# A change to a kernel

A Trainium2 kernel in raw Bass. Each change is traced through the code before it is run; then its result is given, and at the end why.

## The inputs

From the reference program:

~~~python
kernel_name = 'mk_sandwich_d1_jaxref_r8_db61d0'
~~~

The reference program's inputs, by name, type and shape:

~~~text
L0_attn_x: float32 [16, 256, 128]
L0_attn_ln1_g: float32 [2, 128]
L0_attn_ln1_b: float32 [2, 128]
L0_attn_wq: float32 [2, 128, 128]
L0_attn_bq: float32 [2, 128]
L0_attn_wk: float32 [2, 128, 128]
L0_attn_bk: float32 [2, 128]
L0_attn_wv: float32 [2, 128, 128]
L0_attn_bv: float32 [2, 128]
L0_attn_wo: float32 [2, 128, 128]
L0_attn_bo: float32 [2, 128]
L0_attn_ln2_g: float32 [2, 128]
L0_attn_ln2_b: float32 [2, 128]
L0_attn_w1: float32 [2, 128, 512]
L0_attn_b1: float32 [2, 512]
L0_attn_w2: float32 [2, 512, 128]
L0_attn_b2: float32 [2, 128]
L0_attn_lnf_g: float32 [128]
L0_attn_lnf_b: float32 [128]
L0_ffn_w_router: float32 [128, 32]
L0_ffn_w_gate: float32 [32, 128, 128]
L0_ffn_w_up: float32 [32, 128, 128]
L0_ffn_w_down: float32 [32, 128, 128]
~~~

## The kernel

This version passes the check below. Parts that the changes do not touch are left out, as marked.

~~~python
from contextlib import ExitStack
import numpy as np
import concourse.bass as bass
from concourse import mybir
F32 = mybir.dt.float32
BF16 = mybir.dt.bfloat16
U32 = mybir.dt.uint32
ALU = mybir.AluOpType
ACT = mybir.ActivationFunctionType
AX = mybir.AxisListType
P = 128
NB, T = 16, 256
H, HD = 16, 8
L = 2
FF = 512
NCH = FF // P
E, CAP = 32, 160
NT = NB * T // P
HALF = CAP // 2
# ... lines 20 to 24 left out
ROW_PROD = 64
ROW_ALL = 112
ROW_MAX = 113
# ... lines 28 to 34 stand in the diff
    krows = np.zeros((P, T), np.float32)
    for j in range(N_MASK):
        qrows[ROW_MASK + j, [3 * j, P + 1 + 3 * j]] = 1.0
        krows[ROW_MASK + j] = np.where(q < P, np.where(q > 3 * j, BIG, 0.0), np.where(q > P + 1 + 3 * j, BIG, 0.0))
    qrows[ROW_ALL] = (q % 3 == 0) & (q < P)
    krows[ROW_ALL] = np.where(q >= P, BIG, 0.0)
    krows[ROW_MAX:ROW_MAX + 3] = 1.0
# ... lines 42 to 49 stand in the diff
def item_at(n):
    if n < 0 or n > 2 * NB + 3 or n in (1, 3, 2 * NB, 2 * NB + 2):
# ... lines 52 to 54 left out
class Step:
    def __init__(self, s=None, i=None, c=0):
        def at(d):
            if i is None:
                return item_at(s + d)
# ... lines 60 to 73 stand in the diff
        _build(nc, ctx, ins, out)
def _build(nc, ctx, ins, out):
    def sb(name, shape, dt=F32):
        return ctx.enter_context(nc.sbuf_tensor(name, shape, dt))
# ... lines 78 to 80 left out
    def sem(name):
        if name not in sems:
            sems[name] = ctx.enter_context(nc.semaphore(name))
        return sems[name]
    def due(value):
        return not isinstance(value, int) or value > 0
    def hold(eng, value):
        if value is not None and not isinstance(value, int):
            if eng is nc.vector:
# ... lines 90 to 96 stand in the diff
    XR = sb("x_inner", [P, NT * P])
    qst = [sb(f"q_stack{p}", [P, H, T], BF16) for p in range(2)]
    kst = [sb(f"k_stack{p}", [P, H, T], BF16) for p in range(2)]
    vpad = [sb(f"v_pad{p}", [P, 2, H, 32]) for p in range(2)]
    probs = sb("probs", [P, 8, 2 * T])
    hn = sb("hn", [P, 2, P])
    hT = sb("hT", [P, T])
    qk32 = sb("qk32", [P, 2 * T])
    rest = sb("rest", [P, 2 * T])
    parts = sb("parts", [P, 3, 2 * T], BF16)
# ... lines 107 to 110 left out
    yraw = sb("yraw", [P, 2 * T])
    rden = sb("rden", [P, 2 * H])
    yn = sb("yn", [P, 2 * H, HD])
    yT = sb("yT", [P, T])
# ... lines 115 to 120 stand in the diff
    rs = {k: sb(f"rs_{k}", [P, 2, 2]) for k in bn}
    consts = {k: sb(f"c_{k}", [P, v.shape[1]]) for k, v in constants().items()}
    ident = consts["ident"]
# ... lines 124 to 127 left out
    wq = [sb(f"wq{l}", [P, P]) for l in range(L)]
    wk = [sb(f"wk{l}", [P, P]) for l in range(L)]
    wv = [sb(f"wv{l}", [P, P]) for l in range(L)]
# ... lines 131 to 137 stand in the diff
    wr = sb("wr", [P, E])
    zero = sb("zero", [P, 512])
    scratch = sb("scratch", [P, 5])
    wgate = sb("wgate", [P, E, P])
    wup = sb("wup", [P, E, P])
    wdown = sb("wdown", [P, E, P])
    logits = sb("logits", [P, NT * E])
# ... lines 145 to 161 left out
    sm_ps = [ps(f"sm_ps{i}", [P, 2, T]) for i in range(2)]
    pv_ps = ps("pv_ps", [P, 2 * T])
    mt_ps = ps("mt_ps", [P, 2, 512], BF16)
    ma_ps = ps("ma_ps", [P, 512])
    mb_ps = ps("mb_ps", [P, 512])
    block = ctx.enter_context(nc.Block())
    def x_of(buf, b):
        if isinstance(b, int):
            return buf[:, b * 2 * P:(b + 1) * 2 * P]
        return buf[:, bass.ds(b * (2 * P), 2 * P)]
    def tiles(ap):
        return ap.rearrange("p (t c) -> p t c", t=2)
    def tile_of(buf, b, t):
        if isinstance(b, int):
# ... lines 176 to 189 stand in the diff
        buf = (qst[0], qst[1], kst[0], kst[1])[q]
        return buf[0:HALF, :, :].rearrange("p h t -> p (h t)").bitcast(F32).rearrange("p (n c) -> p n c", c=P)
    def sync_tail(sp):
        sp.wait_ge(sem("scattered"), 16 * NT)
        for q in range(4):
            rows = xbuf_d[q * 8 * CAP:(q + 1) * 8 * CAP, :].rearrange("(n p) c -> p n c", p=HALF)
            sp.dma_start(expert_rows(q), rows).then_inc(sem(f"buf_in{q}"), 16)
        for e in range(E):
            sp.wait_ge(sem("y_out"), e + 1)
            rows = ybuf_d[e * CAP:(e + 1) * CAP, :].rearrange("(n p) c -> p n c", p=HALF)
# ... lines 200 to 209 left out
        pool.wait_ge(sem("xt"), NB)
# ... lines 211 to 273 left out
        link(dve.tensor_reduce(small["rev"][:, :], cd, AX.X, ALU.max))
        dve.tensor_tensor(oh, cd, wide(small["rev"][:, :]), ALU.is_equal).then_inc(sem("onehot"), 1)
# ... lines 276 to 279 left out
        for m, bank in enumerate((ma_ps, mb_ps)):
# ... lines 281 to 287 left out
        for m, bank in enumerate(sm_ps):
# ... lines 289 to 300 left out
        link(dve.tensor_tensor(small["to"][:, :], small["slot"][:, :], consts["dump"][:, :], ALU.subtract))
        link(dve.tensor_tensor(small["to"][:, :], small["to"][:, :], small["taken"][:, :], ALU.mult))
        link(dve.tensor_tensor(slot_in[:, :], small["to"][:, :], consts["dump"][:, :], ALU.add))
# ... lines 304 to 340 left out
        pe.wait_ge(sem("xt"), NB)
        pe.wait_ge(sem("exp"), 16 * 2 * NB)
        pe.wait_ge(sem("maxed"), 16 * 2 * NB)
        pe.wait_ge(sem("ffn_out"), 2 * NB)
# ... lines 345 to 355 left out
                pe.wait_ge(sem("gelu"), 4 * 2 * NB)
# ... lines 357 to 367 left out
        for m, bank in enumerate((ma_ps, mb_ps)):
# ... lines 369 to 402 left out
    def _(sp):
        xv = ins["L0_attn_x"].rearrange("b (t p) c -> p (b t) c", p=P)
        xo = XO[:, :].rearrange("p (n c) -> p n c", c=P)
        sp.dma_start(xo[:, 0:2, :], xv[:, 0:2, :]).then_inc(sem("x_first"), 16)
# ... lines 407 to 438 stand in the diff
            sp.dma_start(w[:, :, :], ins["L0_ffn_w_" + name].rearrange("e h f -> h e f")).then_inc(sem("experts_in"), 16)
        sp.wait_ge(sem("zeroed"), 1)
# ... lines 441 to 443 left out
        sp.dma_start(ybuf_d[DUMP:DUMP + P, :], zero[:, 0:P]).then_inc(sem("dram_zero"), 16)
        def read_stack(item, g):
            hs = slice(8 * g, 8 * g + 8)
            d = parts_d[item.p]
# ... lines 448 to 460 stand in the diff
                         nm_rows[:, g, :]).then_inc(sem(f"max_in{g}"), 16)
        def step(w, _):
            if w.next is not None:
                read_stack(w.next, 1)
            if w.cur is not None:
                max_rows(w.cur, 1)
# ... lines 467 to 479 stand in the diff
                read_stack(w.proj, 0)
        run_steps(sp, step)
        sync_tail(sp)
    @block.gpsimd
    def _(pool):
# ... lines 485 to 495 left out
        pool.wait_ge(sem("scratch"), 1)
        def rstd(key, o, count):
            pool.wait_ge(sem(f"mv_{key}"), count)
            pool.tensor_tensor(rs[key][:, :, 0:1], mv[key][:, :, 1:2], eps_mh[:, :, 0:1], ALU.add).then_inc(sem(f"ve_{key}"), 1)
            pool.wait_ge(sem(f"ve_{key}"), o + 1)
            pool.tensor_tensor(rs[key][:, :, 1:2], rs[key][:, :, 0:1], eps_mh[:, :, 1:2], ALU.pow).then_inc(sem(f"rs_{key}"), 1)
        def normalize(key, o, count, dst, src, done):
            rstd(key, o, count)
            pool.tensor_tensor(dst, src, mv[key][:, :, 0:1].to_broadcast([P, 2, P]), ALU.subtract).then_inc(sem(f"sub_{key}"), 1)
            pool.wait_ge(sem(f"sub_{key}"), o + 1)
            pool.wait_ge(sem(f"rs_{key}"), o + 1)
# ... lines 507 to 521 stand in the diff
                pool.wait_ge(sem("f1_norm"), f + 1)
                pool.tensor_tensor(fin[:, :, :], fin[:, :, :], lnf[:, 0:1, :].to_broadcast([P, 2, P]), ALU.mult).then_inc(sem("f1_g"), 1)
                pool.wait_ge(sem("f1_g"), f + 1)
                pool.tensor_tensor(fin[:, :, :], fin[:, :, :], lnf[:, 1:2, :].to_broadcast([P, 2, P]), ALU.add).then_inc(sem("f1_b"), 1)
            if w.proj is not None:
                o = w.proj.o
                pool.wait_ge(sem("qk32"), o + 1)
# ... lines 529 to 535 stand in the diff
                normalize("f2", f, 2 * f + 2, fin[:, :, :], fin[:, :, :], "f2_norm")
# ... lines 537 to 554 stand in the diff
    def _(dve):
        dve.wait_ge(sem("setup_in"), 16 * N_LOADS)
        dve.tensor_copy(identb[:, :], ident[:, :]).then_inc(sem("dve_const"), 1)
        dve.tensor_copy(trib[:, :], consts["tri"][:, :]).then_inc(sem("dve_const"), 1)
        dve.memset(onesb[:, :], 1.0).then_inc(sem("dve_const"), 1)
        dve.memset(scratch[:, :], 0.0).then_inc(sem("scratch"), 1)
# ... lines 561 to 567 stand in the diff
                    last = dve.tensor_copy(buf[p][0:ROWS, h:h + 4, :],
                                           consts[key][0:ROWS, :].rearrange("p (o t) -> p o t", o=1).to_broadcast([ROWS, 4, T]))
        last.then_inc(sem("stack_const"), 1)
        for l in range(L):
# ... lines 572 to 577 stand in the diff
                src = buf[:, t, :] if b is None else tile_of(buf, b, t)
                dve.bn_stats(bn[key][:, t, :], src).then_inc(sem(f"bn_{key}"), 1)
        def aggregate(key, o):
            dve.wait_ge(sem(f"bn_{key}"), 2 * o + 2)
            hold(dve, o)
            for t in range(2):
                dve.bn_aggr(mv[key][:, t, :], bn[key][:, t, :]).then_inc(sem(f"mv_{key}"), 1)
# ... lines 585 to 587 left out
            dve.wait_ge(sem("maxed"), 16 * item.o + 8 * g + 8)
# ... lines 589 to 599 left out
        def minus_max_rows(item, g):
            c = 2 * item.o + g
            dve.wait_ge(sem("nm_mm"), c + 1)
            if due(16 * item.o):
                dve.wait_ge(sem(f"max_in{g}"), 16 * item.o)
            dve.tensor_copy(nm_rows[:, g, :], mt_ps[0:48, g, 0:P]).then_inc(sem("nm_rows"), 1)
        def step(w, _):
            for j in range(H):
                if w.next is not None:
                    o = w.next.o
                    dve.wait_ge(sem("sm_mm"), 16 * o + j + 1)
# ... lines 611 to 631 stand in the diff
                    src = ma_ps[:, :].rearrange("p (n r) -> p n r", r=32)
                    dve.reciprocal(rden[:, :].rearrange("p (n u) -> p n u", u=2), src[:, :, 16:18]).then_inc(sem("rden"), 1)
                    dve.wait_ge(sem("rden"), a.o + 1)
                    if due(a.o):
                        dve.wait_ge(sem("ynt_mm"), a.o)
                    dve.tensor_tensor(yn[:, :, :].rearrange("p (n u) d -> p n u d", u=2),
# ... lines 638 to 692 stand in the diff
    def _(act):
        def step(w, _):
            for j in range(H):
# ... lines 696 to 707 left out
                    act.activation(yraw[:, :], pv_ps[:, :], ACT.Copy).then_inc(sem("yraw"), 1)
                if j == 1 and w.next is not None:
# ... lines 710 to 714 left out
                    for u in range(2):
                        dst = vpad[c.p][:, :, :, :].rearrange("p t (n u) c -> p t n u c", u=2)[:, :, :, u, 8 * u:8 * u + HD]
# ... lines 717 to 764 stand in the diff
    @block.tensor
    def _(pe):
        pe.wait_ge(sem("setup_in"), 16 * N_LOADS)
# ... lines 768 to 775 stand in the diff
                b = a if masked else 1 - a
                x, y = (kst, qst) if transposed else (qst, kst)
                last = pe.matmul(bank[:, a, b * P:(b + 1) * P], x[item.p][rows, h, a * P:(a + 1) * P],
                                 y[item.p][rows, h, b * P:(b + 1) * P], start=True, stop=True)
            return last
        def weigh(item, q):
            pe.wait_ge(sem("exp"), 16 * item.o + 4 * q + 4)
            if q == 0:
                if due(item.o):
                    pe.wait_ge(sem("yraw"), item.o)
# ... lines 786 to 792 stand in the diff
                                     start=(u == 0 and t == 0), stop=(u == 1 and t == 1),
                                     tile_position=(0, 32 * g), skip_group_check=True)
            last.then_inc(sem("pv_mm"), 1)
        def turn_maxima(item, g):
            c = 2 * item.o + g
            pe.wait_ge(sem("nm_parts"), c + 1)
            if due(c):
# ... lines 800 to 812 stand in the diff
                        pe.wait_ge(sem("v_in"), k.o + 1)
# ... lines 814 to 862 stand in the diff
                        last = pe.transpose(mb_ps[:, t * P:(t + 1) * P], hn[:, t, :], ident[:, :])
# ... lines 864 to 873 stand in the diff
                        last = pe.transpose(ma_ps[:, m * P:(m + 1) * P], yraw[:, n * P:(n + 1) * P], ident[:, :])
                    last.then_inc(sem("yt_mm"), 1)
                if j == 4 and w.proj is not None:
                    c = w.proj
                    pe.wait_ge(sem("hT"), c.o + 1)
                    for side, wt in enumerate((wq, wk)):
                        last = pe.matmul(mb_ps[:, side * T:(side + 1) * T], wt[c.l][:, :], hT[:, :], start=True, stop=True)
# ... lines 881 to 927 stand in the diff
                                 "w1", "b1", "w2", "b2", "lnf_g", "lnf_b")]
# ... lines 929 to 943 left out
~~~

## The check

Each version is built for the chip and then run in the instruction-level simulator with its race detector on. The run must end, and the outputs must be finite and agree with the reference within bounds. A version can fail by a data race, a semaphore race, a deadlock, NaN or inf, wrong values, a read of memory that it has not written, or a refusal by the build. The simulator fills memory that was never written with NaN and refuses most reads of bytes that still belong to an earlier tile.

## Change 1, to the kernel above

~~~diff
--- before.py
+++ after.py
@@ -28,7 +28,7 @@
 ROWS = 116
 BLOCKS = [(0, 0), (0, 1), (0, 2), (1, 0), (1, 1), (2, 0)]
 DUMP = E * CAP
-FIRST_LOOP, LAST_LOOP = 3, 13
+FIRST_LOOP, LAST_LOOP = 4, 13
 def constants():
     q = np.arange(T)
     qrows = np.zeros((P, T), np.float32)
@@ -42,8 +42,10 @@
     ident = np.eye(P, dtype=np.float32)
     tri = np.triu(np.ones((P, P), np.float32))
     rev = np.tile(E - np.arange(E, dtype=np.float32), (P, 1))
+    order = np.arange(P).reshape(2, 2, 4, HD).transpose(0, 2, 1, 3).reshape(-1)
+    perm = np.eye(P, dtype=np.float32)[:, order]
     dump = DUMP + np.arange(NT, dtype=np.float32)[None, :] * P + np.arange(P, dtype=np.float32)[:, None]
-    return {"qrows": qrows, "krows": krows, "ident": ident, "tri": tri, "rev": rev, "dump": dump}
+    return {"qrows": qrows, "krows": krows, "ident": ident, "tri": tri, "rev": rev, "dump": dump, "perm": perm}
 class Item:
     def __init__(self, n, o, b, layer, parity):
         self.n, self.o, self.b, self.l, self.p = n, o, b, layer, parity
@@ -60,14 +62,17 @@
             k = c + d
             b = i + k // 2 if k % 2 == 0 else i + (k - 5) // 2
             return Item(None, 2 * i + (k - 2), b, k % 2, k % 2)
+        self.pre = at(3)
+        self.raw = self.pre if self.pre is not None and self.pre.l == 0 else None
+        self.proj = at(2)
+        self.next = at(1)
         self.cur = at(0)
-        self.next = at(1)
-        self.proj = at(2)
-        raw = at(4)
-        self.raw = raw if raw is not None and raw.l == 0 else None
         self.post = at(-1)
         self.last = at(-2)
-        self.final = self.last if self.last is not None and self.last.l == 1 else None
+        self.old = at(-3)
+        old, oldest = self.old, at(-4)
+        self.final = old if old is not None and old.l == 1 else None
+        self.router = oldest if oldest is not None and oldest.l == 1 else None
 def build(nc, ins, out):
     ctx = ExitStack()
     with ctx:
@@ -90,7 +95,7 @@
                 eng.tensor_copy(scratch[:, 0:1], scratch[:, 1:2])
             else:
                 eng.tensor_tensor(scratch[:, 2:3], scratch[:, 3:4], scratch[:, 4:5], ALU.add)
-    parts_d = [nc.dram_tensor(f"parts_d{p}", (2, 3, HD, H, T), BF16, kind="Internal").ap() for p in range(2)]
+    parts_d = [nc.dram_tensor(f"parts_d{p}", (3, 2, HD, H, T), BF16, kind="Internal").ap() for p in range(2)]
     xbuf_d = nc.dram_tensor("xbuf_d", (DUMP + NB * T, P), F32, kind="Internal").ap()
     ybuf_d = nc.dram_tensor("ybuf_d", (DUMP + P, P), F32, kind="Internal").ap()
     XO = sb("x_outer", [P, NT * P])
@@ -115,6 +120,7 @@
     hn2 = sb("hn2", [P, 2, P])
     h2T = sb("h2T", [P, T])
     gel = sb("gel", [P, NCH, T])
+    w_in = gel[:, :, :].rearrange("p k t -> p (k t)").rearrange("p (n c) -> p n c", c=P)
     fin = sb("fin", [P, 2, P])
     bn = {k: sb(f"bn_{k}", [P, 2, 6]) for k in ("raw", "proj", "post", "f1", "f2", "f3")}
     mv = {k: sb(f"mv_{k}", [P, 2, 2]) for k in bn}
@@ -131,7 +137,7 @@
     wo = [sb(f"wo{l}", [P, P]) for l in range(L)]
     w1 = [sb(f"w1{l}", [P, FF]) for l in range(L)]
     w2 = [sb(f"w2{l}", [P, NCH, P]) for l in range(L)]
-    cols = [sb(f"cols{l}", [P, 7 + NCH]) for l in range(L)]
+    cols = sb("cols", [P, 7 + NCH, L])
     bo_row = [sb(f"bo_row{l}", [P, 2, P]) for l in range(L)]
     b2_row = [sb(f"b2_row{l}", [P, 2, P]) for l in range(L)]
     lnf = sb("lnf", [P, 2, P])
@@ -176,14 +182,14 @@
             return buf[:, (2 * b + t) * P:(2 * b + t + 1) * P]
         return buf[:, bass.ds(b * (2 * P) + t * P, P)]
     def run_steps(eng, step):
-        for s in range(-4, 2 * FIRST_LOOP):
+        for s in range(-3, 2 * FIRST_LOOP):
             step(Step(s), None)
         with eng.Fori(FIRST_LOOP, LAST_LOOP + 1) as i:
             for c in range(2):
                 step(Step(i=i, c=c), (i, c))
-        for s in range(2 * LAST_LOOP + 2, 2 * NB + 6):
+        for s in range(2 * LAST_LOOP + 2, 2 * NB + 8):
             step(Step(s), None)
-    N_LOADS = 6 + L * (4 + 48 + 6 + NCH + 4) + 3
+    N_LOADS = len(consts) + L * (6 + 2 + 1 + 4) + 5 + 3
     def xt_tile(n):
         return XR[:, n * P:(n + 1) * P]
     def expert_rows(q):
@@ -407,32 +413,26 @@
         loads = []
         for k in consts:
             loads.append((consts[k][:, :], ins["const_" + k]))
+        for n, name in ((0, "ln1_g"), (1, "ln1_b"), (4, "ln2_g"), (5, "ln2_b"), (6, "bv")):
+            loads.append((cols[:, n, :].rearrange("p (l o) -> p l o", o=1), ins["L0_attn_" + name].rearrange("l (p o) -> p l o", o=1)))
         for l in range(L):
-            col = lambda name: ins["L0_attn_" + name][l].rearrange("(p o) -> p o", o=1)
             row = lambda name: ins["L0_attn_" + name][l:l + 1, :].to_broadcast([P, P])
-            loads += [(wq[l][:, :], ins["L0_attn_wq"][l]), (wk[l][:, :], ins["L0_attn_wk"][l]),
-                      (w1[l][:, :], ins["L0_attn_w1"][l]),
-                      (w2[l][:, :, :], ins["L0_attn_w2"][l].rearrange("(k p) n -> p k n", p=P))]
-            for s in range(2):
-                for u in range(2):
-                    for g in range(4):
-                        a = 64 * s + 16 * g + 8 * u
-                        c = 64 * s + 32 * u + 8 * g
-                        loads.append((wv[l][:, a:a + HD], ins["L0_attn_wv"][l][:, c:c + HD]))
-                        loads.append((wo[l][a:a + HD, :], ins["L0_attn_wo"][l][c:c + HD, :]))
-                        loads.append((cols[l][a:a + HD, 6:7], col("bv")[c:c + HD, :]))
-            for n, name in enumerate(("ln1_g", "ln1_b", "bq", "bk", "ln2_g", "ln2_b")):
-                loads.append((cols[l][:, n:n + 1], col(name)))
-            for c in range(NCH):
-                loads.append((cols[l][:, 7 + c:8 + c], ins["L0_attn_b1"][l, c * P:(c + 1) * P].rearrange("(p o) -> p o", o=1)))
+            for n, name in ((2, "bq"), (3, "bk")):
+                loads.append((cols[:, n, l:l + 1], ins["L0_attn_" + name][l].rearrange("(h d o) -> d h o", h=H, o=1)))
+            for n, name in enumerate(("wq", "wk", "wv", "wo")):
+                loads.append((w_in[:, 4 * l + n, :], ins["L0_attn_" + name][l]))
+            loads += [(w1[l][:, :], ins["L0_attn_w1"][l]),
+                      (w2[l][:, :, :], ins["L0_attn_w2"][l].rearrange("(k p) n -> p k n", p=P)),
+                      (cols[:, 7:7 + NCH, l:l + 1], ins["L0_attn_b1"][l].rearrange("(k p o) -> p k o", p=P, o=1))]
             for t in range(2):
                 loads.append((bo_row[l][:, t, :], row("bo")))
                 loads.append((b2_row[l][:, t, :], row("b2")))
         loads.append((lnf[:, 0, :], ins["L0_attn_lnf_g"].rearrange("(o c) -> o c", o=1).to_broadcast([P, P])))
         loads.append((lnf[:, 1, :], ins["L0_attn_lnf_b"].rearrange("(o c) -> o c", o=1).to_broadcast([P, P])))
         loads.append((wr[:, :], ins["L0_ffn_w_router"]))
-        for dst, src in loads:
-            sp.dma_start(dst, src).then_inc(sem("setup_in"), 16)
+        with nc.allow_non_contiguous_dma(reason="a vector goes to one element a partition"):
+            for dst, src in loads:
+                sp.dma_start(dst, src).then_inc(sem("setup_in"), 16)
         assert len(loads) == N_LOADS, len(loads)
         sp.dma_start(xo[:, 2:, :], xv[:, 2:, :]).then_inc(sem("x_rest"), 16)
         for w, name in ((wgate, "gate"), (wup, "up"), (wdown, "down")):
@@ -448,13 +448,13 @@
             if due(16 * item.o - 32 + 8 * g + 8):
                 sp.wait_ge(sem("st_mm"), 16 * item.o - 32 + 8 * g + 8)
             sp.wait_ge(sem("stack_const"), 1)
-            sp.wait_ge(sem("parts_out"), 96 * item.o + 96)
-            for n, (a, _) in enumerate(BLOCKS):
-                sp.dma_start(qst[item.p][ROW_PROD + 8 * n:ROW_PROD + 8 * n + 8, hs, :],
-                             d[0, a][:, hs, :]).then_inc(sem(f"stack_in{g}"), 16)
-            for n, m in ((0, 3), (3, 2), (5, 1)):
-                sp.dma_start(kst[item.p][ROW_PROD + 8 * n:ROW_PROD + 8 * (n + m), hs, :],
-                             d[1, 0:m].rearrange("a d h t -> (a d) h t")[:, hs, :]).then_inc(sem(f"stack_in{g}"), 16)
+            sp.wait_ge(sem("parts_out"), 16 * item.o + 16)
+            for n, m, a in ((0, 3, 0), (3, 2, 1), (5, 1, 2)):
+                rows = slice(ROW_PROD + 8 * n, ROW_PROD + 8 * (n + m))
+                q = d[a, 0:1][:, :, hs, :].rearrange("n d h t -> n d (h t)")
+                sp.dma_start(qst[item.p][rows, hs, :], q.to_broadcast([m, HD, 8 * T])).then_inc(sem(f"stack_in{g}"), 16)
+                k = d[0:m, 1][:, :, hs, :].rearrange("n d h t -> n d (h t)")
+                sp.dma_start(kst[item.p][rows, hs, :], k).then_inc(sem(f"stack_in{g}"), 16)
         def max_rows(item, g):
             sp.wait_ge(sem("nm_rows"), 2 * item.o + g + 1)
             sp.dma_start(qst[item.p][ROW_MAX:ROW_MAX + 3, 8 * g:8 * g + 8, :],
@@ -467,13 +467,11 @@
             if w.proj is not None:
                 c = w.proj
                 if isinstance(c.o, int):
-                    if due(144 * (c.o - 1)):
-                        sp.wait_ge(sem("stack_in1"), 144 * (c.o - 1))
+                    if due(96 * (c.o - 1)):
+                        sp.wait_ge(sem("stack_in1"), 96 * (c.o - 1))
                 sp.wait_ge(sem("parts"), c.o + 1)
-                for a in range(3):
-                    for side in range(2):
-                        sp.dma_start(parts_d[c.p][side, a].rearrange("d h t -> h d t"),
-                                     parts[:, a, side * T:(side + 1) * T]).then_inc(sem("parts_out"), 16)
+                sp.dma_start(parts_d[c.p].rearrange("a s d h t -> (d h) (a s) t"),
+                             parts[:, :, :].rearrange("p a (s t) -> p (a s) t", s=2)).then_inc(sem("parts_out"), 16)
             if w.next is not None:
                 max_rows(w.next, 0)
             if w.proj is not None:
@@ -507,15 +505,9 @@
             hold(pool, o)
             pool.tensor_tensor(dst, dst, rs[key][:, :, 1:2].to_broadcast([P, 2, P]), ALU.mult).then_inc(sem(done), 1)
         def step(w, _):
-            if w.proj is not None:
-                o = w.proj.o
-                if due(o):
-                    pool.wait_ge(sem("hn_mm"), o)
-                normalize("proj", o, 2 * o + 2, hn[:, :, :], tiles(x_of(XR, w.proj.b)), "hn")
-            if w.post is not None:
-                a = w.post
-                pool.wait_ge(sem("setup_bo"), L)
-                pool.tensor_tensor(tiles(x_of(XR, a.b)), tiles(x_of(XR, a.b)), bo_row[a.l][:, :, :], ALU.add).then_inc(sem("bo_add"), 1)
+            if w.router is not None:
+                f = w.router.b
+                normalize("f3", f, 2 * f + 2, tiles(x_of(XR, f)), tiles(x_of(XO, f)), "xt")
             if w.final is not None:
                 f = w.final.b
                 normalize("f1", f, 2 * f + 2, fin[:, :, :], tiles(x_of(XR, f)), "f1_norm")
@@ -529,7 +521,12 @@
                 if due(o):
                     pool.wait_ge(sem("part1"), o)
                 pool.tensor_tensor(rest[:, :], qk32[:, :], parts[:, 0, :], ALU.subtract).then_inc(sem("rest"), 1)
-                pool.wait_ge(sem("part1"), o + 1)
+            if w.post is not None:
+                a = w.post
+                pool.wait_ge(sem("setup_bo"), L)
+                pool.tensor_tensor(tiles(x_of(XR, a.b)), tiles(x_of(XR, a.b)), bo_row[a.l][:, :, :], ALU.add).then_inc(sem("bo_add"), 1)
+            if w.proj is not None:
+                pool.wait_ge(sem("part1"), w.proj.o + 1)
                 pool.tensor_tensor(parts[:, 2, :], rest[:, :], parts[:, 1, :], ALU.subtract).then_inc(sem("parts"), 1)
             if w.final is not None:
                 f = w.final.b
@@ -537,18 +534,20 @@
                 pool.wait_ge(sem("f2_norm"), f + 1)
                 hold(pool, f)
                 pool.tensor_tensor(tiles(x_of(XO, f)), tiles(x_of(XO, f)), fin[:, :, :], ALU.add).then_inc(sem("x_attn"), 1)
+            if w.raw is not None:
+                r = w.raw.b
+                normalize("raw", r, 2 * r + 2, tiles(x_of(XR, r)), tiles(x_of(XO, r)), "x_inner")
+            if w.pre is not None:
+                o = w.pre.o
+                if due(o):
+                    pool.wait_ge(sem("hn_mm"), o)
+                normalize("proj", o, 2 * o + 2, hn[:, :, :], tiles(x_of(XR, w.pre.b)), "hn")
             if w.post is not None:
                 a = w.post
                 if due(a.o):
                     pool.wait_ge(sem("hn2_mm"), a.o)
                 normalize("post", a.o, 2 * a.o + 2, hn2[:, :, :], tiles(x_of(XR, a.b)), "hn2")
                 pool.tensor_tensor(tiles(x_of(XR, a.b)), tiles(x_of(XR, a.b)), b2_row[a.l][:, :, :], ALU.add).then_inc(sem("b2_add"), 1)
-            if w.final is not None:
-                f = w.final.b
-                normalize("f3", f, 2 * f + 2, tiles(x_of(XR, f)), tiles(x_of(XO, f)), "xt")
-            if w.raw is not None:
-                r = w.raw.b
-                normalize("raw", r, 2 * r + 2, tiles(x_of(XR, r)), tiles(x_of(XO, r)), "x_inner")
         run_steps(pool, step)
         pool_tail(pool)
     @block.vector
@@ -561,7 +560,15 @@
         dve.memset(nm_parts[:, :, :, :], 0.0).then_inc(sem("scratch"), 1)
         dve.wait_ge(sem("scratch"), 2)
         for l in range(L):
-            dve.tensor_copy(yraw[:, l * P:(l + 1) * P], cols[l][:, 6:7].to_broadcast([P, P])).then_inc(sem("bv_wide"), 1)
+            for n, w in ((0, wq), (1, wk)):
+                dve.tensor_copy(w[l][:, :].rearrange("p (d h) -> p d h", h=H),
+                                w_in[:, 4 * l + n, :].rearrange("p (h d) -> p d h", h=H)).then_inc(sem("w_order"), 1)
+            for s in range(2):
+                half = slice(64 * s, 64 * s + 64)
+                dve.tensor_copy(wv[l][:, half].rearrange("p (g u d) -> p g u d", g=4, u=2),
+                                w_in[:, 4 * l + 2, half].rearrange("p (u g d) -> p g u d", g=4, u=2)).then_inc(sem("w_order"), 1)
+        for l in range(L):
+            dve.tensor_copy(yraw[:, l * P:(l + 1) * P], cols[:, 6, l:l + 1].to_broadcast([P, P])).then_inc(sem("bv_wide"), 1)
         for p in range(2):
             for buf, key in ((qst, "qrows"), (kst, "krows")):
                 for h in range(0, H, 4):
@@ -572,6 +579,9 @@
             dve.wait_ge(sem("bo_mm"), L)
             dve.tensor_tensor(bo_row[l][:, :, :], bo_row[l][:, :, :], ma_ps[:, l * P:(l + 1) * P].rearrange(
                 "p (o c) -> p o c", o=1).to_broadcast([P, 2, P]), ALU.add).then_inc(sem("setup_bo"), 1)
+        for l in range(L):
+            dve.wait_ge(sem("wo_order_mm"), L)
+            dve.tensor_copy(wo[l][:, :], mb_ps[:, l * P:(l + 1) * P]).then_inc(sem("w_order"), 1)
         def stats(key, buf, b):
             hold(dve, b)
             for t in range(2):
@@ -611,21 +621,32 @@
                     dve.tensor_reduce(maxes[w.next.p][:, j, :], sm_ps[j % 2][:, :, :], AX.X, ALU.max).then_inc(sem("maxed"), 1)
                 if j == 0 and w.cur is not None:
                     minus_max(w.cur, 1)
-                if j == 0 and w.proj is not None:
-                    if w.proj.l == 0:
-                        dve.wait_ge(sem("x_inner"), w.proj.b + 1)
-                    if due(w.proj.o):
-                        dve.wait_ge(sem("sub_proj"), w.proj.o)
-                    stats("proj", XR, w.proj.b)
-                if j == 1 and w.proj is not None:
-                    aggregate("proj", w.proj.o)
-                if j == 2 and w.cur is not None:
+                if j == 1 and w.router is not None:
+                    f = w.router.b
+                    dve.wait_ge(sem("x_attn"), f + 1)
+                    if due(f):
+                        dve.wait_ge(sem("sub_f3"), f)
+                    stats("f3", XO, f)
+                    aggregate("f3", f)
+                if j == 1 and w.final is not None:
+                    f = w.final.b
+                    dve.wait_ge(sem("ffn_out"), w.final.o + 1)
+                    if due(f):
+                        dve.wait_ge(sem("sub_f1"), f)
+                    stats("f1", XR, f)
+                    aggregate("f1", f)
+                if j == 3 and w.cur is not None:
                     minus_max_rows(w.cur, 1)
-                if j == 2 and w.last is not None:
-                    e = w.last
-                    dve.wait_ge(sem("w2_mm"), e.o + 1)
-                    dve.wait_ge(sem("b2_add"), e.o + 1)
-                    dve.tensor_tensor(x_of(XR, e.b), ma_ps[:, 0:2 * P], x_of(XR, e.b), ALU.add).then_inc(sem("ffn_out"), 1)
+                if j == 2 and w.raw is not None:
+                    r = w.raw.b
+                    if isinstance(r, int) and r == 0:
+                        dve.wait_ge(sem("x_first"), 16)
+                    elif isinstance(r, int) and r == 1:
+                        dve.wait_ge(sem("x_rest"), 16)
+                    if due(r):
+                        dve.wait_ge(sem("sub_raw"), r)
+                    stats("raw", XO, r)
+                    aggregate("raw", r)
                 if j == 4 and w.post is not None:
                     a = w.post
                     dve.wait_ge(sem("yt_mm"), a.o + 1)
@@ -638,55 +659,44 @@
                                       src[:, :, 0:16].rearrange("p n (u d) -> p n u d", u=2),
                                       rden[:, :].rearrange("p (n u o) -> p n u o", u=2, o=1).to_broadcast([P, H, 2, HD]),
                                       ALU.mult).then_inc(sem("yn"), 1)
-                if j == 5 and w.final is not None:
-                    f = w.final.b
-                    dve.wait_ge(sem("ffn_out"), w.final.o + 1)
-                    if due(f):
-                        dve.wait_ge(sem("sub_f1"), f)
-                    stats("f1", XR, f)
-                    aggregate("f1", f)
-                if j == 6 and w.proj is not None:
+                if j == 7 and w.proj is not None:
                     dve.wait_ge(sem("rest"), w.proj.o + 1)
                     dve.tensor_copy(parts[:, 1, :], rest[:, :]).then_inc(sem("part1"), 1)
                 if j == 8 and w.next is not None:
                     minus_max(w.next, 0)
-                if j == 9 and w.post is not None:
-                    a = w.post
-                    dve.wait_ge(sem("wo_mm"), a.o + 1)
-                    dve.wait_ge(sem("bo_add"), a.o + 1)
-                    dve.tensor_tensor(x_of(XR, a.b), ma_ps[:, 0:2 * P], x_of(XR, a.b), ALU.add).then_inc(sem("attn_out"), 1)
-                    dve.wait_ge(sem("attn_out"), a.o + 1)
-                    if due(a.o):
-                        dve.wait_ge(sem("sub_post"), a.o)
-                    stats("post", XR, a.b)
-                if j == 10 and w.post is not None:
-                    aggregate("post", w.post.o)
-                if j == 10 and w.next is not None:
-                    minus_max_rows(w.next, 0)
-                if j == 11 and w.final is not None:
+                if j == 8 and w.final is not None:
                     f = w.final.b
                     dve.wait_ge(sem("f1_b"), f + 1)
                     if due(f):
                         dve.wait_ge(sem("sub_f2"), f)
                     stats("f2", fin, None)
                     aggregate("f2", f)
-                if j == 15 and w.final is not None:
-                    f = w.final.b
-                    dve.wait_ge(sem("x_attn"), f + 1)
-                    if due(f):
-                        dve.wait_ge(sem("sub_f3"), f)
-                    stats("f3", XO, f)
-                    aggregate("f3", f)
-                if j == 15 and w.raw is not None:
-                    r = w.raw.b
-                    if isinstance(r, int) and r == 0:
-                        dve.wait_ge(sem("x_first"), 16)
-                    elif isinstance(r, int) and r == 1:
-                        dve.wait_ge(sem("x_rest"), 16)
-                    if due(r):
-                        dve.wait_ge(sem("sub_raw"), r)
-                    stats("raw", XO, r)
-                    aggregate("raw", r)
+                if j == 10 and w.next is not None:
+                    minus_max_rows(w.next, 0)
+            if w.last is not None:
+                e = w.last
+                dve.wait_ge(sem("w2_mm"), e.o + 1)
+                dve.wait_ge(sem("b2_add"), e.o + 1)
+                dve.tensor_tensor(x_of(XR, e.b), ma_ps[:, 0:2 * P], x_of(XR, e.b), ALU.add).then_inc(sem("ffn_out"), 1)
+            if w.pre is not None:
+                if w.pre.l == 0:
+                    dve.wait_ge(sem("x_inner"), w.pre.b + 1)
+                elif w.last is not None:
+                    dve.wait_ge(sem("ffn_out"), w.last.o + 1)
+                if due(w.pre.o):
+                    dve.wait_ge(sem("sub_proj"), w.pre.o)
+                stats("proj", XR, w.pre.b)
+                aggregate("proj", w.pre.o)
+            if w.post is not None:
+                a = w.post
+                dve.wait_ge(sem("wo_mm"), a.o + 1)
+                dve.wait_ge(sem("bo_add"), a.o + 1)
+                dve.tensor_tensor(x_of(XR, a.b), ma_ps[:, 0:2 * P], x_of(XR, a.b), ALU.add).then_inc(sem("attn_out"), 1)
+                dve.wait_ge(sem("attn_out"), a.o + 1)
+                if due(a.o):
+                    dve.wait_ge(sem("sub_post"), a.o)
+                stats("post", XR, a.b)
+                aggregate("post", a.o)
         run_steps(dve, step)
         vector_tail(dve)
     @block.scalar
@@ -717,48 +727,48 @@
                         src = ma_ps[:, 0:2 * P].rearrange("p (t n u d) -> p t n u d", t=2, u=2, d=HD)[:, :, :, u, :]
                         last = act.activation(dst, src, ACT.Copy)
                     last.then_inc(sem("v_in"), 1)
-                if j == 3 and w.proj is not None:
+                if j == 2 and w.proj is not None:
                     c = w.proj
                     act.wait_ge(sem("hn_mm"), c.o + 1)
                     if due(c.o):
                         act.wait_ge(sem("v_mm"), c.o)
-                    act.activation(hT[:, :], mb_ps[:, 0:T], ACT.Identity, scale=cols[c.l][:, 0:1],
-                                   bias=cols[c.l][:, 1:2]).then_inc(sem("hT"), 1)
-                if j == 5 and w.proj is not None:
+                    act.activation(hT[:, :], mb_ps[:, 0:T], ACT.Identity, scale=cols[:, 0, c.l:c.l + 1],
+                                   bias=cols[:, 1, c.l:c.l + 1]).then_inc(sem("hT"), 1)
+                if j == 4 and w.proj is not None:
                     c = w.proj
                     act.wait_ge(sem("qk_mm"), c.o + 1)
                     if due(c.o):
                         act.wait_ge(sem("rest"), c.o)
-                    if due(96 * c.o):
-                        act.wait_ge(sem("parts_out"), 96 * c.o)
+                    if due(16 * c.o):
+                        act.wait_ge(sem("parts_out"), 16 * c.o)
                     for side in range(2):
                         half = slice(side * T, (side + 1) * T)
-                        bias = cols[c.l][:, 2 + side:3 + side]
+                        bias = cols[:, 2 + side, c.l:c.l + 1]
                         act.activation(qk32[:, half], mb_ps[:, half], ACT.Identity, bias=bias)
                         last = act.activation(parts[:, 0, half], mb_ps[:, half], ACT.Identity, bias=bias)
                     last.then_inc(sem("qk32"), 1)
-                if j == 7 and w.post is not None:
-                    a = w.post
-                    act.wait_ge(sem("ynt_mm"), a.o + 1)
-                    if due(a.o):
-                        act.wait_ge(sem("wo_mm"), a.o)
-                    act.activation(yT[:, :], mb_ps[:, 0:T], ACT.Copy).then_inc(sem("yT"), 1)
-                if j == 13 and w.post is not None:
-                    a = w.post
+                if j == 6 and w.last is not None:
+                    a = w.last
                     act.wait_ge(sem("hn2_mm"), a.o + 1)
                     if due(2 * a.o):
                         act.wait_ge(sem("u_mm"), 2 * a.o)
-                    act.activation(h2T[:, :], mb_ps[:, 0:T], ACT.Identity, scale=cols[a.l][:, 4:5],
-                                   bias=cols[a.l][:, 5:6]).then_inc(sem("h2T"), 1)
-                if j == 15 and w.post is not None:
-                    a = w.post
+                    act.activation(h2T[:, :], mb_ps[:, 0:T], ACT.Identity, scale=cols[:, 4, a.l:a.l + 1],
+                                   bias=cols[:, 5, a.l:a.l + 1]).then_inc(sem("h2T"), 1)
+                if j == 8 and w.last is not None:
+                    a = w.last
                     if due(a.o):
                         act.wait_ge(sem("w2_mm"), a.o)
                     for c in range(NCH):
                         act.wait_ge(sem("u_mm"), 2 * a.o + 1 + c // 2)
                         src = (ma_ps, mb_ps)[c // 2]
                         act.activation(gel[:, c, :], src[:, (c % 2) * T:(c % 2 + 1) * T], ACT.Gelu,
-                                       bias=cols[a.l][:, 7 + c:8 + c]).then_inc(sem("gelu"), 1)
+                                       bias=cols[:, 7 + c, a.l:a.l + 1]).then_inc(sem("gelu"), 1)
+                if j == 13 and w.post is not None:
+                    a = w.post
+                    act.wait_ge(sem("ynt_mm"), a.o + 1)
+                    if due(a.o):
+                        act.wait_ge(sem("wo_mm"), a.o)
+                    act.activation(yT[:, :], mb_ps[:, 0:T], ACT.Copy).then_inc(sem("yT"), 1)
         act.wait_ge(sem("setup_in"), 16 * N_LOADS)
         run_steps(act, step)
         scalar_tail(act)
@@ -768,8 +778,12 @@
         pe.wait_ge(sem("dve_const"), 3)
         pe.wait_ge(sem("bv_wide"), L)
         for l in range(L):
-            pe.matmul(ma_ps[:, l * P:(l + 1) * P], yraw[:, l * P:(l + 1) * P], wo[l][:, :],
+            pe.matmul(ma_ps[:, l * P:(l + 1) * P], yraw[:, l * P:(l + 1) * P], w_in[:, 4 * l + 3, :],
                       start=True, stop=True).then_inc(sem("bo_mm"), 1)
+            pe.matmul(mb_ps[:, l * P:(l + 1) * P], consts["perm"][:, :], w_in[:, 4 * l + 3, :],
+                      start=True, stop=True).then_inc(sem("wo_order_mm"), 1)
+        pe.wait_ge(sem("setup_bo"), L)
+        pe.wait_ge(sem("w_order"), 5 * L)
         def scores(bank, item, h, maxima, masked, transposed):
             rows = slice(0 if masked else ROW_PROD, ROWS if maxima else ROW_MAX)
             for a in range(2):
@@ -786,7 +800,7 @@
             s, u = q // 2, q % 2
             for t in range(2):
                 for g in range(4):
-                    h = 16 * 0 + 8 * s + 4 * u + g
+                    h = 8 * s + 4 * u + g
                     last = pe.matmul(pv_ps[32 * g:32 * g + 32, s * T:(s + 1) * T],
                                      vpad[item.p][:, t, 8 * s + 2 * g + u, :],
                                      probs[:, h % 8, t * T:(t + 1) * T],
@@ -800,13 +814,21 @@
                 pe.wait_ge(sem("nm_rows"), c)
             pe.transpose(mt_ps[:, g, 0:P], nm_parts[:, g, :, :].rearrange("p a b -> p (a b)"),
                          identb[:, :]).then_inc(sem("nm_mm"), 1)
+        def row_scores(k, h):
+            if h % 8 == 0:
+                if due(96 * (k.o + 1)):
+                    pe.wait_ge(sem(f"stack_in{h // 8}"), 96 * (k.o + 1))
+            if due(16 * k.o + h - 1):
+                pe.wait_ge(sem("maxed"), 16 * k.o + h - 1)
+            scores(sm_ps[h % 2], k, h, False, True, False)
+            scores(sm_ps[h % 2], k, h, False, False, False).then_inc(sem("sm_mm"), 1)
         def step(w, _):
             for j in range(H):
                 if w.cur is not None:
                     k = w.cur
                     if j % 8 == 0:
-                        if due(144 * (k.o + 1)):
-                            pe.wait_ge(sem(f"stack_in{j // 8}"), 144 * (k.o + 1))
+                        if due(96 * (k.o + 1)):
+                            pe.wait_ge(sem(f"stack_in{j // 8}"), 96 * (k.o + 1))
                         if due(16 * (k.o + 1)):
                             pe.wait_ge(sem(f"max_in{j // 8}"), 16 * (k.o + 1))
                     if j == 0:
@@ -814,49 +836,33 @@
                     if due(16 * k.o + j - 1):
                         pe.wait_ge(sem("exp"), 16 * k.o + j - 1)
                     scores(st_ps[j % 2], k, j, True, True, True)
-                if w.next is not None:
-                    k = w.next
-                    if j % 8 == 0:
-                        if due(144 * (k.o + 1)):
-                            pe.wait_ge(sem(f"stack_in{j // 8}"), 144 * (k.o + 1))
-                    if due(16 * k.o + j - 1):
-                        pe.wait_ge(sem("maxed"), 16 * k.o + j - 1)
-                    scores(sm_ps[j % 2], k, j, False, True, False)
-                    scores(sm_ps[j % 2], k, j, False, False, False).then_inc(sem("sm_mm"), 1)
+                if w.next is not None and j <= 10:
+                    row_scores(w.next, j)
                 if w.cur is not None:
                     scores(st_ps[j % 2], w.cur, j, True, False, True).then_inc(sem("st_mm"), 1)
+                if w.next is not None and j in (10, 11, 12):
+                    for h in {10: (11, 12, 13), 11: (14,), 12: (15,)}[j]:
+                        row_scores(w.next, h)
                 if j == 1 and w.post is not None:
                     weigh(w.post, 3)
-                if j == 1 and w.cur is not None:
-                    turn_maxima(w.cur, 1)
                 if j == 1 and w.next is not None:
                     c = w.next
                     if w.last is not None:
-                        pe.wait_ge(sem("gelu"), 4 * w.last.o + 2)
+                        pe.wait_ge(sem("attn_out"), w.last.o + 1)
                     else:
                         if due(c.o):
                             pe.wait_ge(sem("v_in"), c.o)
-                        if w.post is not None and due(w.post.o):
-                            pe.wait_ge(sem("ffn_out"), w.post.o)
+                        if w.old is not None:
+                            pe.wait_ge(sem("ffn_out"), w.old.o + 1)
                     for t in range(2):
                         last = pe.matmul(ma_ps[:, t * P:(t + 1) * P], hT[:, t * P:(t + 1) * P], wv[c.l][:, :],
                                          start=True, stop=True)
                     last.then_inc(sem("v_mm"), 1)
-                if j == 2 and w.last is not None:
-                    e = w.last
-                    if w.next is not None:
-                        pe.wait_ge(sem("v_in"), w.next.o + 1)
-                    pe.wait_ge(sem("gelu"), 4 * e.o + 4)
-                    for t in range(2):
-                        for c in range(NCH):
-                            last = pe.matmul(ma_ps[:, t * P:(t + 1) * P], gel[:, c, t * P:(t + 1) * P],
-                                             w2[e.l][:, c, :], start=(c == 0), stop=(c == NCH - 1))
-                    last.then_inc(sem("w2_mm"), 1)
+                if j == 2 and w.cur is not None:
+                    turn_maxima(w.cur, 1)
                 if j == 2 and w.proj is not None:
                     c = w.proj
-                    if w.last is not None:
-                        pe.wait_ge(sem("gelu"), 4 * w.last.o + 4)
-                    elif due(c.o):
+                    if due(c.o):
                         pe.wait_ge(sem("qk32"), c.o)
                     pe.wait_ge(sem("hn"), c.o + 1)
                     for t in range(2):
@@ -864,10 +870,12 @@
                     last.then_inc(sem("hn_mm"), 1)
                 if j == 3 and w.post is not None:
                     a = w.post
-                    if due(a.o):
-                        pe.wait_ge(sem("ffn_out"), a.o)
-                    if w.last is None and w.next is not None:
+                    if w.next is not None:
                         pe.wait_ge(sem("v_in"), w.next.o + 1)
+                    elif w.last is not None:
+                        pe.wait_ge(sem("attn_out"), w.last.o + 1)
+                    elif w.old is not None:
+                        pe.wait_ge(sem("ffn_out"), w.old.o + 1)
                     pe.wait_ge(sem("yraw"), a.o + 1)
                     for n in range(4):
                         m = 2 * (n % 2) + n // 2
@@ -881,47 +889,63 @@
                     last.then_inc(sem("qk_mm"), 1)
                 if j == 5 and w.cur is not None:
                     weigh(w.cur, 0)
-                if j == 6 and w.post is not None:
-                    a = w.post
+                if j == 6 and w.last is not None:
+                    a = w.last
                     if w.proj is not None:
                         pe.wait_ge(sem("qk32"), w.proj.o + 1)
+                    pe.wait_ge(sem("hn2"), a.o + 1)
+                    for t in range(2):
+                        last = pe.transpose(mb_ps[:, t * P:(t + 1) * P], hn2[:, t, :], ident[:, :])
+                    last.then_inc(sem("hn2_mm"), 1)
+                if j == 8 and w.last is not None:
+                    a = w.last
+                    if w.post is not None:
+                        pe.wait_ge(sem("yn"), w.post.o + 1)
+                    elif w.next is not None:
+                        pe.wait_ge(sem("v_in"), w.next.o + 1)
                     else:
-                        if due(4 * a.o):
-                            pe.wait_ge(sem("gelu"), 4 * a.o)
-                        if w.next is not None:
+                        pe.wait_ge(sem("attn_out"), a.o + 1)
+                    pe.wait_ge(sem("h2T"), a.o + 1)
+                    for m, bank in enumerate((ma_ps, mb_ps)):
+                        for c in range(2):
+                            last = pe.matmul(bank[:, c * T:(c + 1) * T], w1[a.l][:, (2 * m + c) * P:(2 * m + c + 1) * P],
+                                             h2T[:, :], start=True, stop=True)
+                        last.then_inc(sem("u_mm"), 1)
+                if j == 9 and w.cur is not None:
+                    weigh(w.cur, 1)
+                if j == 9 and w.next is not None:
+                    turn_maxima(w.next, 0)
+                if j == 12 and w.last is not None:
+                    e = w.last
+                    pe.wait_ge(sem("gelu"), 4 * e.o + 4)
+                    for t in range(2):
+                        for c in range(NCH):
+                            last = pe.matmul(ma_ps[:, t * P:(t + 1) * P], gel[:, c, t * P:(t + 1) * P],
+                                             w2[e.l][:, c, :], start=(c == 0), stop=(c == NCH - 1))
+                    last.then_inc(sem("w2_mm"), 1)
+                if j == 13 and w.cur is not None:
+                    weigh(w.cur, 2)
+                if j == 13 and w.post is not None:
+                    a = w.post
+                    if w.last is None:
+                        if w.proj is not None:
+                            pe.wait_ge(sem("qk32"), w.proj.o + 1)
+                        elif w.next is not None:
                             pe.wait_ge(sem("qk32"), w.next.o + 1)
                     pe.wait_ge(sem("yn"), a.o + 1)
                     yv = yn[:, :, :].rearrange("p (t m) d -> p t (m d)", t=2)
                     for t in range(2):
                         last = pe.transpose(mb_ps[:, t * P:(t + 1) * P], yv[:, t, :], ident[:, :])
                     last.then_inc(sem("ynt_mm"), 1)
-                if j == 8 and w.post is not None:
+                if j == 15 and w.post is not None:
                     a = w.post
+                    if w.last is not None:
+                        pe.wait_ge(sem("ffn_out"), w.last.o + 1)
                     pe.wait_ge(sem("yT"), a.o + 1)
                     for t in range(2):
                         last = pe.matmul(ma_ps[:, t * P:(t + 1) * P], yT[:, t * P:(t + 1) * P], wo[a.l][:, :],
                                          start=True, stop=True)
                     last.then_inc(sem("wo_mm"), 1)
-                if j == 9 and w.cur is not None:
-                    weigh(w.cur, 1)
-                if j == 9 and w.next is not None:
-                    turn_maxima(w.next, 0)
-                if j == 12 and w.post is not None:
-                    a = w.post
-                    pe.wait_ge(sem("hn2"), a.o + 1)
-                    for t in range(2):
-                        last = pe.transpose(mb_ps[:, t * P:(t + 1) * P], hn2[:, t, :], ident[:, :])
-                    last.then_inc(sem("hn2_mm"), 1)
-                if j == 13 and w.cur is not None:
-                    weigh(w.cur, 2)
-                if j == 14 and w.post is not None:
-                    a = w.post
-                    pe.wait_ge(sem("h2T"), a.o + 1)
-                    for m, bank in enumerate((ma_ps, mb_ps)):
-                        for c in range(2):
-                            last = pe.matmul(bank[:, c * T:(c + 1) * T], w1[a.l][:, (2 * m + c) * P:(2 * m + c + 1) * P],
-                                             h2T[:, :], start=True, stop=True)
-                        last.then_inc(sem("u_mm"), 1)
         run_steps(pe, step)
         tensor_tail(pe)
 _INS = ["L0_attn_" + n for n in ("x", "ln1_g", "ln1_b", "wq", "bq", "wk", "bk", "wv", "bv", "wo", "bo", "ln2_g", "ln2_b",
~~~

### Trace

1. Hunks in order.
- `FIRST_LOOP` 3 to 4.
- New constant `perm`.
- `Step`: adds `pre` (+3), `old` (-3), `router` (-4); `final` moves to -3.
- `parts_d` becomes (3, 2, HD, H, T).
- `w_in` is a view of `gel`; `cols` becomes one tensor.
- Steps run -3..39; `N_LOADS` is rewritten.
- Loads: whole weights go into `w_in`; `bq`, `bk` load as "d h o".
- `read_stack`: 6 DMAs with a broadcast; `parts_out` counts 16, `stack_in` 96 per item.
- Pool: f3, raw, proj, `bo_add` reordered.
- DVE setup: `w_order` copies. DVE step: `ffn_out`, proj stats and `attn_out` move after the `j` loop.
- ACT: `hT` j=2, `qk32` j=4, `h2T` j=6, `gelu` j=8, `yT` j=13.
- PE: setup matmuls into `mb_ps`, `row_scores`, new slots for users of `ma_ps` and `mb_ps`.

2. Counts. Loads: 7 constants + 5 + 2·(2+4+3+4) + 3 = 41; `N_LOADS` = 7 + 2·13 + 8 = 41. `w_order`: 2·(2+2) + 2 = 10 = `5 * L`. `stack_in`: 6 DMAs · 16 = 96. `w_in` has 1024/128 = 8 blocks, highest index 7. All four agree.

3. Items. In the loop, `k` even gives n = 2i+k, b = n/2, o = n-2; `k` odd gives b = (n-5)/2, o = n-2. Valid n are 0, 2, 4..31, 33, 35: 32 items. The body of `item_at` is left out; counting in order gives o(0)=0, o(2)=1, o(31)=29, o(33)=30, o(35)=31. The loop covers s = 8..27, so n runs 4..30, inside the regular range. Step -3 has `pre` = 0; step 39 has `router` = 35.

4. Setup aliasing. `w_in` is read by the DVE `w_order` copies and PE matmuls; its first overwrite is `gelu`, behind `u_mm`, which PE issues after `pe.wait_ge(sem("w_order"), 5 * L)`. That wait needs the `wo` copies, which need `wo_order_mm` = L. Both PSUM banks are released by `setup_bo` and `w_order` before PE steps. Closed by those two waits.

5. Does the later `ffn_out` reach the proj statistics? `pre` n odd has b = (n-5)/2, written by layer-0 item n-5 = s-2 = `last`; `dve.wait_ge(sem("ffn_out"), w.last.o + 1)` sits between them. It does.

6. `ma_ps` in a full step. v (j=1) waits `attn_out` of `last`; yt (j=3) waits `v_in`; u (j=8) waits `yn`; w2 (j=12) waits `gelu` 4e+4; wo (j=15) waits `ffn_out`. DVE's `ffn_out` after its loop needs `w2_mm` (PE j=12) and `maxed` 15, whose `sm_mm` PE issues at j=12 before w2. No cycle, and each writer waits for the previous reader.

7. `mb_ps` in a full step. Writers: hn (j=2), qk (j=4), hn2 (j=6), u (j=8), ynt (j=13). qk waits `hT`; hn2 waits `qk32`; u waits `h2T`; ynt follows the j=12 wait on `gelu` 4e+4. The last access of the step is ACT's `act.activation(yT[:, :], mb_ps[:, 0:T], ACT.Copy)`. Is it done before the next step's hn transpose? PE at j=15 waits `sem("yT"), a.o + 1` whenever `post` exists. Yes.

8. `mb_ps` when `post` is None. Step 2: proj = 4 (o=2), next None, cur = 2, post None, last = 0. PE writes u into `mb_ps`, then waits `gelu` 4 at j=12. The next writer (step 3, j=2) is behind that wait. Step 3: last None, post = 2, proj = 5; ynt waits `qk32` proj.o+1. Step 1: proj None, next = 2, post = 0; ynt waits `qk32` 2. Tail, step 33: proj = 35, last = 31, regular. Step 34: post = 33, last None, proj None, next = 35; waits `qk32` 32. Step 35: last = 33, proj None; hn2 follows step 34's `yT` wait. Step 36: ynt follows step 35's `gelu` wait. Every edge is covered.

9. `ma_ps` edges. Step 2 u: post and next None, waits `attn_out` 1. Step 3 v (next = 4): last None, `old` = 0, waits `ffn_out` 1; yt waits `v_in`; wo follows ynt's `yn` wait. Step 4: v waits `attn_out` 2; post None, so u waits `v_in`. Step 5: post = 4, last None, old = 2, `ffn_out` 2. Step 33: next and post None; u waits `attn_out` 30. Step 34: v waits `ffn_out` of old = 31. Step 36: yt waits `ffn_out` of old = 33. Step 32: post = 31, last = 30, next = 33, regular. Step 31: next None, yt waits `attn_out` of last. No gap.

10. `hT` reuse. ACT j=2 overwrites `hT` after `v_mm` ≥ c.o; the previous item's v matmul is PE j=1 of the same step or earlier, and its qk matmul precedes it in PE order; the Trainium skill, "PSUM — Partial Sum Buffer", states that matmuls complete in program order. Closed.

11. Pool cycle? Pool order: f3 (DVE j=1), f1 (DVE j=1), `rest` (`qk32`, ACT j=4), `parts` (`part1`, DVE j=7), f2 (DVE j=8, needs `f1_b`, already issued), raw (DVE j=2), proj and post (DVE after loop). DVE after the loop waits `x_inner` (pool, earlier), `b2_add` of the previous step, `bo_add`. Next step PE j=2 needs `hn`, which needs DVE proj stats, which need nothing from that next step. Acyclic.

12. `XR` ownership. f3 writes `XR[f]` at step n+4, after `x_attn` → f2 → f1 chain of the previous step. `bo_add` of `post` writes `XR[b]`, last read by pool's proj normalize four steps earlier, whose `sub_proj` pool waited on. `b2_add` follows normalize's `sub_post` wait. `fin` rewrite by f1 of f+1 against the `x_attn` read of f: f1 waits `mv_f1`; DVE waited `x_attn` f+1 for the router one step before. Ordered. `parts[:, 2]` rewrite against the previous DMA read: ACT waits `parts_out` 16·o before `qk32`, which gates `rest` and `part1`.

13. Semaphore sharing. `parts_out` has one DMA per item and the next needs `qk32`, which waited for the former: unambiguous. `stack_in0` for item o+1 is issued at the end of SP step s (as proj) behind `st_mm` of o-1 and `parts`; PE waits 96(o+1) at j=0 of that step, before qk at j=4, which gates `parts`. `stack_in1` for item o+1 waits `st_mm` 16(o-1)+16, issued, in a step with o-1 as `cur` and o as `next`, at PE j=15 after the j=8 wait for item o. Both close.

14. Values. wq columns become (d h), so partition = 16d+h, matching "(d h)" in the store and "d h o" for the bias. q blocks repeat a = 0,0,0,1,1,2, k blocks 0,1,2,0,1,0, as `BLOCKS`. `order[64s+16g+8u+d]` = 64s+32u+8g+d; `perm[k, m]` = 1 at k = order[m], so `perm.T @ wo` gives the old row order. The bo product now uses unpermuted `bv` and `wo` together. Consistent.

15. Builder legality. "(d h)" and "(a s)" are adjacent dims; the q view `d[a, 0:1]` is [1, 8, 2048] with (h t) contiguous, broadcast on the source side, which the Trainium skill, "DMA: Bandwidth & Descriptors", permits. The `bq` load pairs a [128, 1] destination with an [8, 16, 1] source, and the stack loads pair [24, 8, 256] with [3, 8, 2048]: element counts match, dimension shapes differ; whether the builder accepts this the Trainium skill does not say. SBUF grows by 512 bytes per partition for `perm`.

16. Weighing. No certain fault appears in the printed lines. The residual risks, in order met, are a build refusal of the reshaped DMAs and a race on left-out lines. The riskiest new access is PE's j=2 write of `mb_ps` after ACT's `yT` read, closed by `pe.wait_ge(sem("yT"), a.o + 1)`. The forecast is a pass.

Verdict before the run: it passes the check (chance of passing: 57 in 100).

### Result

The version failed with a data race.

~~~text
RaceCondition: Single-core race (core 0)
WRITE(scratch) without proper synchronization with prior op WRITE(scratch) which is DVE instruction #383, but this WRITE is only synchronized with DVE instructions through #382.
Prior Instruction I-2448 : DVE TensorCopy wait:S[bn_f3]>=R[DVE_tmp_2255] out=[dt.float32@scratch_set:[[5, 128], [1, 1]]] in=[dt.float32@scratch_set+1:[[5, 128], [1, 1]]] 
Current Instruction I-2458 : DVE TensorCopy wait:S[sub_raw]>=R[DVE_tmp_2455] out=[dt.float32@scratch_set:[[5, 128], [1, 1]]] in=[dt.float32@scratch_set+1:[[5, 128], [1, 1]]] 
~~~

## Why change 1 failed

Another version passed the same check. Against the failing version:

~~~diff
--- before.py
+++ after.py
@@ -89,12 +89,15 @@
         return sems[name]
     def due(value):
         return not isinstance(value, int) or value > 0
+    n_holds = [0]
     def hold(eng, value):
         if value is not None and not isinstance(value, int):
+            n_holds[0] += 1
+            to = scratch[:, n_holds[0]:n_holds[0] + 1]
             if eng is nc.vector:
-                eng.tensor_copy(scratch[:, 0:1], scratch[:, 1:2])
+                eng.tensor_copy(to, scratch[:, 0:1])
             else:
-                eng.tensor_tensor(scratch[:, 2:3], scratch[:, 3:4], scratch[:, 4:5], ALU.add)
+                eng.tensor_tensor(to, scratch[:, 0:1], scratch[:, 0:1], ALU.add)
     parts_d = [nc.dram_tensor(f"parts_d{p}", (3, 2, HD, H, T), BF16, kind="Internal").ap() for p in range(2)]
     xbuf_d = nc.dram_tensor("xbuf_d", (DUMP + NB * T, P), F32, kind="Internal").ap()
     ybuf_d = nc.dram_tensor("ybuf_d", (DUMP + P, P), F32, kind="Internal").ap()
@@ -143,7 +146,7 @@
     lnf = sb("lnf", [P, 2, P])
     wr = sb("wr", [P, E])
     zero = sb("zero", [P, 512])
-    scratch = sb("scratch", [P, 5])
+    scratch = sb("scratch", [P, 64])
     wgate = sb("wgate", [P, E, P])
     wup = sb("wup", [P, E, P])
     wdown = sb("wdown", [P, E, P])
@@ -445,10 +448,11 @@
         def read_stack(item, g):
             hs = slice(8 * g, 8 * g + 8)
             d = parts_d[item.p]
-            if due(16 * item.o - 32 + 8 * g + 8):
+            sp.wait_ge(sem("stack_const"), 1)
+            if g == 0:
+                sp.wait_ge(sem("parts_out"), 16 * item.o + 16)
+            if (g == 1 or isinstance(item.o, int)) and due(16 * item.o - 32 + 8 * g + 8):
                 sp.wait_ge(sem("st_mm"), 16 * item.o - 32 + 8 * g + 8)
-            sp.wait_ge(sem("stack_const"), 1)
-            sp.wait_ge(sem("parts_out"), 16 * item.o + 16)
             for n, m, a in ((0, 3, 0), (3, 2, 1), (5, 1, 2)):
                 rows = slice(ROW_PROD + 8 * n, ROW_PROD + 8 * (n + m))
                 q = d[a, 0:1][:, :, hs, :].rearrange("n d h t -> n d (h t)")
~~~

The race is between two `hold(dve, …)` dummies, both `eng.tensor_copy(scratch[:, 0:1], scratch[:, 1:2])`. They are emitted only inside `Fori`, where the value is not an int. The checker's rule, taken from the message, is that two DVE writes to the same bytes need proper synchronization even on one engine.

In the `c = 1` body, `router` (k = -3) and `raw` (k = 4) now share a step. I-2448 is the hold in `aggregate("f3", f)`, behind `bn_f3`. I-2458 is the hold in `stats("raw", XO, r)`, behind `sub_raw`. The `bn_f3` wait reaches only the last `bn_stats`, likely #382; the hold is #383. `sub_raw` ≥ r was met two steps earlier. The j=2 `sm_mm` wait traces through PE to `maxed` 16·o+1, the j=0 reduce.

In the passing kernel, f3 (odd steps) and raw (even steps) never shared a step. The next hold came after `minus_max(w.cur, 1)`, whose left-out lines likely closed the chain.

The repair gives each hold its own column, `to = scratch[:, n_holds[0]:n_holds[0] + 1]`, in a `[P, 64]` tensor, which removes the shared destination. Its `read_stack` hunk changes only SP waits and does not touch `scratch`; the run does not show whether that hunk was needed.

Only the checker objects: both writes copy the zero left by `dve.memset(scratch[:, :], 0.0)`, and no printed line reads column 0.

The trace in hindsight. No step visited `scratch`. Step 1 reduced the DVE hunk to "`ffn_out`, proj stats and `attn_out` move after the `j` loop" and left out the moves of the f3 statistics to j=1 and the raw statistics to j=2. Step 11 listed "f3 (DVE j=1)" and "raw (DVE j=2)" only to look for a wait cycle. The trace never opened `stats` or `aggregate`.

The printed code shows `hold(dve, b)` and `hold(dve, o)` inside them, and `hold` writing `scratch[:, 0:1]` on every DVE call whose value is neither `None` nor an int. The parities in `Step` put `router` and `raw` in the same odd step. Listing the waits between those two holds would have given only `sm_mm` and `sub_raw`, neither downstream of the first hold.

Step 16's "No certain fault appears in the printed lines" is therefore false. The counts in steps 2, 3 and 13 recount correctly, and the trace named no second fault.

To carry over. When calls to a helper are reordered on one engine in a raw Bass loop, open the helper and list every buffer it writes, dummy scratch writes included. For each newly adjacent pair of writes to the same bytes off TensorE, find a wait that can be met only once the earlier write has completed, or an explicit drain.
